# A change to a kernel

A Trainium2 kernel in Tile for eight cores. Each change is traced through the code before it is run; then its result is given, and at the end why.

## The inputs

From the reference program:

~~~python
kernel_name = 'mk_decoder_postln_d1_seqx_r8_c1697f'
~~~

The reference program's inputs, by name, type and shape, before any split over the cores:

~~~text
x: bfloat16 [8, 128, 128]
ctx_1024: bfloat16 [8, 128, 128]
mask_BxS2_ff0: bfloat16 [8, 128]
L0_attn_gate_w: bfloat16 [128, 1, 7]
L0_attn_gate_b: bfloat16 [128]
L0_attn_cand_w: bfloat16 [128, 1, 7]
L0_attn_cand_b: bfloat16 [128]
L0_attn_log_decay: bfloat16 [128]
L0_attn_out_w: bfloat16 [128, 128]
L0_attn_out_b: bfloat16 [128]
L0_attn_norm_w: bfloat16 [128]
L0_xattn_Wq: bfloat16 [128, 128]
L0_xattn_bq: bfloat16 [128]
L0_xattn_Wk: bfloat16 [128, 128]
L0_xattn_bk: bfloat16 [128]
L0_xattn_Wv: bfloat16 [128, 128]
L0_xattn_bv: bfloat16 [128]
L0_xattn_Wp: bfloat16 [128, 128]
L0_xattn_bp: bfloat16 [128]
L0_ffn_router_gate: bfloat16 [8, 128]
L0_ffn_w_gate: bfloat16 [8, 512, 128]
L0_ffn_router_up: bfloat16 [8, 128]
L0_ffn_w_up: bfloat16 [8, 512, 128]
L0_ffn_router_down: bfloat16 [8, 512]
L0_ffn_w_down: bfloat16 [8, 128, 512]
~~~

## The kernel

This version passes the check below.

~~~python
import math
import ml_dtypes
import numpy as np
from concourse import mybir
F32 = mybir.dt.float32
BF = mybir.dt.bfloat16
F16 = mybir.dt.float16
ALU = mybir.AluOpType
ACTF = mybir.ActivationFunctionType
AX = mybir.AxisListType
ET = mybir.EngineType
CAP = 3.3895e38
RMS_EPS = 1.1920929e-07
LN_EPS = 1e-05
C3 = ("core_a", "core_b", "hbm")
def input_shard_spec():
    return {
        "x": (C3, None, None),
        "ctx_1024": (C3, None, None),
        "mask_BxS2_ff0": (C3, None),
    }
def kernel(tc, ins, outs):
    nc = tc.nc
    out = outs[0]
    P = 128
    H = 16
    r = np.arange(P)
    d = r[None, :] - r[:, None]
    parts = [np.where(d > 0, -CAP, CAP), np.where(d < 0, -CAP, CAP), (r[:, None] % 32 // 8 == np.arange(4)[None, :]), (r[:, None] % 32 == np.arange(16)[None, :])]
    cst = nc.inline_tensor(np.concatenate([np.asarray(a, np.float32) for a in parts], axis=1).astype(ml_dtypes.bfloat16), name="consts")
    with tc.sbuf_pool(name="c", bufs=1) as cp, tc.psum_pool(name="ps", bufs=8) as pp:
        def T(name, shape, dt=BF):
            return cp.tile(shape, dt, name=name)
        def PS(shape, dt=F32):
            return pp.tile(shape, dt, name="bank", tag="bank")
        xTp = T("xTp", [P, 160])
        xs_ = T("x_s", [P, P]); ctx = T("ctx", [P, P]); ow = T("ow", [P, P])
        con = T("con", [P, 2 * P + 20]); sel = T("sel", [P, 16], F16); idt = T("idt", [P, 2 * P]); onb = T("onb", [P, P])
        gw = T("gw", [P, 7]); cw = T("cw", [P, 7])
        gbr = T("gbr", [1, P]); cbr = T("cbr", [1, P])
        bvb = T("bvb", [P, P]); bqc = T("bqc", [P, 1]); bqf = T("bqf", [P, 1], F32)
        ldec = T("ldec", [P, 1]); bk = T("bk", [P, 1]); obc = T("obc", [P, 1]); nwc = T("nwc", [P, 1]); bpl = T("bpl", [P, 1])
        wq = T("wq", [P, P]); wk = T("wk", [P, P]); wv = T("wv", [P, P]); wp = T("wp", [P, P])
        mcol = T("mcol", [P, 1]); mrow = T("mrow", [P, P])
        rgu = T("rgu", [16, P]); rdn = T("rdn", [8, 512])
        wg = [T("wg%d" % i, [P, 1024]) for i in range(4)]
        wu = [T("wu%d" % i, [P, 1024]) for i in range(4)]
        wd = [T("wd%d" % i, [P, 4, 512]) for i in range(2)]
        I = {k: v[tuple(slice(None) for _ in v.shape)] for k, v in ins.items()}
        row = lambda a: a.unsqueeze(0)
        col = lambda a: a.unsqueeze(1)
        sp, pool = nc.sync.dma_start, nc.gpsimd.dma_start
        ident = idt[:, 0:P]; cen = idt[:, P:2 * P]
        capq, capk = (con[:, P * i:P * i + P] for i in range(2))
        hm = con[:, 2 * P:2 * P + 4]
        bI = lambda t, n: t.unsqueeze(1).to_broadcast([P, n, P])
        bW = lambda w, lo, n: w[:, lo:lo + n].unsqueeze(2).to_broadcast([P, n, P])
        SC = 1.0 / (8.0 ** 0.5)
        with tc.manual_schedule():
            sp(out=xs_[:], in_=I["x"][0])
            nc.scalar.preload_act_table_set("exp_and_others")
            sp(out=gw[:], in_=I["L0_attn_gate_w"].rearrange("d o k -> d (o k)"))
            sp(out=cw[:], in_=I["L0_attn_cand_w"].rearrange("d o k -> d (o k)"))
            sp(out=ow[:], in_=I["L0_attn_out_w"])
            sp(out=nwc[:], in_=col(I["L0_attn_norm_w"]))
            sp(out=wq[:], in_=I["L0_xattn_Wq"])
            sp(out=obc[:], in_=col(I["L0_attn_out_b"]))
            sp(out=ctx[:], in_=I["ctx_1024"][0])
            sp(out=wk[:], in_=I["L0_xattn_Wk"])
            sp(out=bk[:], in_=col(I["L0_xattn_bk"]))
            sp(out=mcol[:], in_=I["mask_BxS2_ff0"].rearrange("o s -> s o"))
            sp(out=wp[:], in_=I["L0_xattn_Wp"])
            sp(out=rgu[0:8, :], in_=I["L0_ffn_router_gate"])
            sp(out=rgu[8:16, :], in_=I["L0_ffn_router_up"])
            sp(out=bpl[:], in_=col(I["L0_xattn_bp"]))
            sp(out=bqc[:], in_=col(I["L0_xattn_bq"]))
            for i in range(4):
                nc.sync.dma_start_transpose(out=wg[i][:], in_=I["L0_ffn_w_gate"][2 * i:2 * i + 2].rearrange("e i h -> (e i) h"))
            for i in range(4):
                nc.sync.dma_start_transpose(out=wu[i][:], in_=I["L0_ffn_w_up"][2 * i:2 * i + 2].rearrange("e i h -> (e i) h"))
            for i in range(2):
                nc.sync.dma_start_transpose(out=wd[i][:], in_=I["L0_ffn_w_down"][4 * i:4 * i + 4].rearrange("e h i -> (e h) i"))
            nc.vector.memset(onb[:], 1.0)
            nc.gpsimd.affine_select(out=ident, in_=onb[:], pattern=[[1, P]], compare_op=ALU.is_equal, fill=0.0, base=0, channel_multiplier=-1)
            pool(out=gbr[:], in_=row(I["L0_attn_gate_b"]))
            pool(out=cbr[:], in_=row(I["L0_attn_cand_b"]))
            pool(out=con[:], in_=cst[:, :])
            pool(out=ldec[:], in_=col(I["L0_attn_log_decay"]))
            wz = T("wz", [P, 512])
            nc.vector.memset(wz[:], 0.0)
            nc.vector.memset(xTp[:, 0:16], 0.0)
            nc.vector.memset(xTp[:, 144:160], 0.0)
            ones = T("ones", [1, P]); halves = T("halves", [1, P])
            nhalf = T("nhalf", [P, 1], F32); epsq = T("epsq", [P, 1], F32)
            eps = T("eps", [P, 2], F32); epc = T("epc", [P, 2], F16)
            nc.vector.memset(ones[:], 1.0)
            nc.vector.memset(halves[:], 0.5)
            nc.vector.memset(nhalf[:], -0.5)
            nc.vector.memset(epsq[:], LN_EPS)
            nc.vector.memset(eps[:, 0:1], RMS_EPS)
            nc.vector.memset(eps[:, 1:2], LN_EPS)
            e0 = float(np.float16(math.sqrt(P * LN_EPS) * 0.99))
            nc.vector.memset(epc[:, 0:1], e0)
            nc.vector.memset(epc[:, 1:2], math.sqrt(P * LN_EPS - e0 * e0))
            v9 = T("v9", [P, H, 9])
            nc.vector.memset(v9[:, :, 8:9], 1.0)
            id16 = T("id16", [P, P], F16)
            nc.vector.tensor_copy(id16[:], ident)
            nc.vector.tensor_scalar(out=cen, in0=ident, scalar1=-1.0 / P, scalar2=None, op0=ALU.add)
            def warm(n, w_=512):
                w = PS([P, 512])
                for _ in range(n):
                    nc.tensor.matmul(w[:, 0:w_], lhsT=wz[:, 0:P], rhs=wz[:, 0:w_], start=True, stop=True)
            S = [None] * 4; st = [None] * 4
            def qmask(j):
                S[j] = PS([P, 4, P])
                nc.tensor.matmul(S[j][:], lhsT=ident, rhs=bI(cmq[:], 4), start=True, stop=False)
            def kmask(j):
                st[j] = PS([P, 4, P])
                nc.tensor.matmul(st[j][:], lhsT=ident, rhs=bI(cmk[:], 4), start=True, stop=False)
            def rsqrt(dst, src, mul, eps_, between=None):
                t = T(dst.name + "_t", [P, 1], F32)
                nc.scalar.activation(t[:], src, ACTF.Ln, scale=mul, bias=eps_)
                if between:
                    between()
                return nc.scalar.activation(dst[:], t[:], ACTF.Exp, scale=-0.5)
            warm(4)
            xtp = PS([P, P], BF)
            nc.tensor.transpose(xtp[:], xs_[:], ident)
            warm(1)
            gwh = T("gwh", [P, 7]); gwf = T("gwf", [P, 7], F32); cwf = T("cwf", [P, 7], F32); nwf = T("nwf", [P, 2], F32)
            dga = T("dga", [P, 4, P]); dgb = [T("dgb%d" % k, [P, P]) for k in range(3)]
            dca = T("dca", [P, 2, P]); dcb = T("dcb", [P, 4, P]); dcc = T("dcc", [P, P])
            xpT = T("xpT", [P, P], F16)
            owT = T("owT", [P, P]); ctxT = T("ctxT", [P, P]); own = T("own", [P, P], F16); inwc = T("inwc", [P, P], F16)
            xc = T("xc", [P, P], F32); xsq = T("xsq", [P, P], F32); ex2 = T("ex2", [P, 1], F32)
            wqc = T("wqc", [P, P], F16); wqn = T("wqn", [P, P], F16); owq = T("owq", [P, P], F16)
            bks = T("bks", [P, 1], F32); kT = T("kT", [P, P]); owTc = T("owTc", [P, P], F16)
            cmq = T("cmq", [P, P]); cmk = T("cmk", [P, P]); mcf = T("mcf", [P, 1], F32)
            tap = lambda k: xTp[:, 13 + k:13 + k + P]
            xT = xTp[:, 16:144]
            nc.vector.tensor_copy(xTp[:, 16:144], xtp[:])
            nc.vector.tensor_scalar(out=gwf[:], in0=gw[:], scalar1=0.5, scalar2=None, op0=ALU.mult)
            nc.vector.tensor_scalar(out=gwh[:], in0=gw[:], scalar1=0.5, scalar2=None, op0=ALU.mult)
            nc.vector.tensor_tensor(out=dga[:], in0=bI(ident, 4), in1=bW(gwh, 0, 4), op=ALU.mult)
            nc.vector.tensor_copy(cwf[:], cw[:])
            nc.vector.tensor_tensor(out=dca[:], in0=bI(ident, 2), in1=bW(cw, 4, 2), op=ALU.mult)
            nc.vector.tensor_copy(nwf[:, 0:1], nwc[:])
            nc.vector.tensor_copy(nwf[:, 1:2], obc[:])
            nc.vector.tensor_scalar(out=own[:], in0=ow[:], scalar1=nwf[:, 0:1], scalar2=0.5, op0=ALU.mult, op1=ALU.mult)
            nc.vector.tensor_scalar(out=xpT[:], in0=xtp[:], scalar1=nwf[:, 1:2], scalar2=None, op0=ALU.add)
            nc.vector.tensor_scalar(out=inwc[:], in0=cen, scalar1=nwf[:, 0:1], scalar2=None, op0=ALU.mult)
            nc.gpsimd.tensor_tensor(out=dcb[:], in0=bI(ident, 4), in1=bW(cw, 0, 4), op=ALU.mult)
            pool(out=mrow[:], in_=I["mask_BxS2_ff0"].to_broadcast([P, P]))
            pool(out=wv[:], in_=I["L0_xattn_Wv"])
            pool(out=bvb[:], in_=row(I["L0_xattn_bv"]).to_broadcast([P, P]))
            for k in range(3):
                nc.scalar.activation(dgb[k][:], ident, ACTF.Copy, scale=gwf[:, 4 + k:5 + k])
            nc.scalar.activation(dcc[:], ident, ACTF.Copy, scale=cwf[:, 6:7])
            conv = PS([P, 2, P]); xcp = PS([P, P]); trp = PS([P, P], BF); trc = PS([P, P], BF); wcp = PS([P, P]); ocp = PS([P, P])
            nc.tensor.matmul(conv[:, 0, :], lhsT=gbr[:], rhs=halves[:], start=True, stop=False)
            nc.tensor.matmul(conv[:, 1, :], lhsT=cbr[:], rhs=ones[:], start=False, stop=False)
            cv = lambda t, l, k, stop=False: nc.tensor.matmul(conv[:, t, :], lhsT=l, rhs=tap(k), start=False, stop=stop)
            nc.tensor.matmul(xcp[:], lhsT=xT, rhs=cen, start=True, stop=True)
            warm(1)
            cv(0, dgb[0][:], 4)
            cv(0, dgb[1][:], 5)
            for k in range(4):
                cv(0, dga[:, k, :], k)
            cv(0, dgb[2][:], 6)
            for k in range(4):
                cv(1, dcb[:, k, :], k)
            for k in range(2):
                cv(1, dca[:, k, :], 4 + k)
            cv(1, dcc[:], 6, True)
            nc.tensor.transpose(trp[:], ow[:], ident)
            nc.tensor.matmul(wcp[:], lhsT=cen, rhs=wq[:], start=True, stop=True)
            nc.tensor.transpose(trc[:], ctx[:], ident)
            nc.tensor.matmul(ocp[:], lhsT=own[:], rhs=cen, start=True, stop=True)
            decay = T("decay", [P, 1], F32); exe = T("exe", [P, 1], F32)
            nc.scalar.activation(xsq[:], xcp[:], ACTF.Square, accum_out=ex2[:])
            nc.scalar.activation(exe[:], ex2[:], ACTF.Copy, scale=1.0 / P, bias=LN_EPS)
            nc.scalar.activation(decay[:], ldec[:], ACTF.Exp)
            nc.scalar.copy(xc[:], xcp[:])
            th = T("th", [P, 2, P], F32)
            nc.scalar.activation(th[:], conv[:], ACTF.Tanh)
            nc.scalar.preload_act_table_set("natural_log_exp_and_others")
            nc.vector.tensor_scalar(out=owT[:], in0=trp[:], scalar1=0.5, scalar2=None, op0=ALU.mult)
            nc.vector.tensor_copy(wqc[:], wcp[:])
            kp = PS([P, P])
            awx = PS([P, 2, P]); awp = awx[:, 0, :]; xwp = awx[:, 1, :]
            nc.tensor.matmul(awp, lhsT=own[:], rhs=wqc[:], start=True, stop=True)
            nc.tensor.matmul(xwp, lhsT=xT, rhs=wqc[:], start=True, stop=True)
            gated = T("gated", [P, P], F32)
            nc.vector.scalar_tensor_tensor(out=gated[:], in0=th[:, 0, :], scalar=1.0, in1=th[:, 1, :], op0=ALU.add, op1=ALU.mult)
            nc.vector.tensor_copy(owTc[:], ocp[:])
            hT = T("hT", [P, P])
            nc.vector.tensor_tensor_scan(out=hT[:], data0=decay[:].to_broadcast([P, P]), data1=gated[:], initial=0.0, op0=ALU.mult, op1=ALU.add)
            nc.vector.tensor_copy(ctxT[:], trc[:])
            nc.vector.tensor_scalar(out=bks[:], in0=bk[:], scalar1=SC, scalar2=None, op0=ALU.mult)
            nc.vector.tensor_tensor(out=cmq[:], in0=capq, in1=mrow[:], op=ALU.min)
            ya = PS([P, P]); yb = PS([P, P])
            nc.tensor.matmul(ya[:], lhsT=xpT[:], rhs=ident, start=True, stop=False)
            nc.tensor.matmul(yb[:], lhsT=xpT[:], rhs=inwc[:], start=True, stop=False)
            nc.tensor.matmul(ya[:], lhsT=hT[:], rhs=owT[:], start=False, stop=True)
            nc.tensor.matmul(yb[:], lhsT=hT[:], rhs=owTc[:], start=False, stop=True)
            nc.tensor.matmul(kp[:], lhsT=wk[:], rhs=ctxT[:], start=True, stop=True)
            qmask(0)
            qmask(1)
            qmask(2)
            rwp = PS([P, 16 + P], BF); rtp = rwp[:, 0:16]; wpTp = rwp[:, 16:16 + P]
            rT = T("rT", [P, 17]); wpT = T("wpT", [P, P], F32); rc = T("rc", [P, 17], F32)
            nc.tensor.transpose(rtp, rgu[:], ident[0:16, 0:16])
            nc.tensor.transpose(wpTp, wp[:], ident)
            xW = T("xW", [P, P], F16)
            sq = T("sq", [P, P], F32); ss = T("ss", [P, 1], F32); rr = T("rr", [P, 1], F32)
            nc.scalar.activation(sq[:], ya[:], ACTF.Square, accum_out=ss[:])
            rsqrt(rr, ss[:], 1.0 / P, eps[:, 0:1], lambda: nc.scalar.copy(mcf[:], mcol[:]))
            nc.scalar.copy(owq[:], awp)
            nc.scalar.copy(xW[:], xwp)
            ync = T("ync", [P, P], F32)
            scr = T("scr", [P, P], F32); scr2 = T("scr2", [P, P], F32)
            c2 = T("c2", [P, 1], F32); d2 = T("d2", [P, 1], F32)
            nc.vector.scalar_tensor_tensor(out=scr[:], in0=yb[:], scalar=2.0 / P, in1=xc[:], op0=ALU.mult, op1=ALU.mult, accum_out=d2[:])
            nc.vector.tensor_copy(ync[:], yb[:])
            nc.vector.tensor_scalar(out=wqn[:], in0=wqc[:], scalar1=nwf[:, 0:1], scalar2=None, op0=ALU.mult)
            nc.vector.scalar_tensor_tensor(out=scr2[:], in0=yb[:], scalar=1.0 / P, in1=ync[:], op0=ALU.mult, op1=ALU.mult, accum_out=c2[:])
            nc.scalar.copy(rT[:, 0:16], rtp)
            nc.scalar.copy(rT[:, 16:17], bpl[:])
            nc.scalar.copy(wpT[:], wpTp)
            v1 = T("v1", [P, 1], F32); rs1 = T("rs1", [P, 1], F32)
            nc.vector.tensor_scalar(out=cmk[:], in0=capk, scalar1=mcf[:], scalar2=None, op0=ALU.min)
            nc.vector.tensor_scalar(out=v1[:], in0=c2[:], scalar1=rr[:], scalar2=d2[:], op0=ALU.mult, op1=ALU.add)
            nc.vector.tensor_scalar(out=kT[:], in0=kp[:], scalar1=SC, scalar2=bks[:], op0=ALU.mult, op1=ALU.add)
            qw = T("qw", [P, P], F16)
            k16 = T("k16", [P, 4, P])
            nc.gpsimd.tensor_tensor(out=k16[:], in0=bI(kT[:], 4), in1=bW(hm, 0, 4), op=ALU.mult)
            nc.gpsimd.tensor_copy(sel[:], con[:, 2 * P + 4:2 * P + 20])
            pool(out=rdn[:], in_=I["L0_ffn_router_down"])
            rcp = PS([P, 17]); ywp = PS([P, P]); vp = PS([P, P])
            nc.tensor.matmul(ywp[:], lhsT=xpT[:], rhs=wqn[:], start=True, stop=False)
            nc.tensor.matmul(ywp[:], lhsT=hT[:], rhs=owq[:], start=False, stop=True)
            nc.tensor.matmul(rcp[:], lhsT=cen, rhs=rT[:], start=True, stop=True)
            nc.tensor.matmul(vp[:], lhsT=ctxT[:], rhs=wv[:], start=True, stop=True)
            kmask(0)
            kmask(1)
            wrp = PS([P, 16]); wrh = T("wrh", [P, 16], F16); wrl = T("wrl", [P, 16], F16)
            nc.vector.scalar_tensor_tensor(out=qw[:], in0=ywp[:], scalar=rr[:], in1=xW[:], op0=ALU.mult, op1=ALU.add)
            wsum = T("wsum", [P, 1], F32); wpc = T("wpc", [P, P], F16)
            nc.vector.tensor_reduce(out=wsum[:], in_=wp[:], axis=AX.X, op=ALU.add)
            rsqrt(rs1, v1[:], rr[:], exe[:], lambda: nc.scalar.copy(rc[:], rcp[:]))
            nc.scalar.copy(bqf[:], bqc[:])
            nc.scalar.preload_act_table_set("exp_and_others")
            dr = T("dr", [P, P], F16)
            nc.vector.tensor_scalar(out=dr[:], in0=ident, scalar1=rs1[:], scalar2=None, op0=ALU.mult)
            nc.vector.tensor_tensor(out=v9[:, :, 0:8], in0=vp[:].rearrange("p (h c) -> p h c", c=8), in1=bvb[:].rearrange("p (h c) -> p h c", c=8), op=ALU.add)
            nm = [T("nm%d" % j, [P, 4]) for j in range(4)]
            pT = [T("pT%d" % j, [P, 4, P]) for j in range(4)]
            qp = PS([P, P])
            nc.tensor.matmul(qp[:], lhsT=qw[:], rhs=dr[:], start=True, stop=True)
            nc.tensor.matmul(wrp[:], lhsT=wpT[:], rhs=rc[:, 0:16], start=True, stop=True)
            qmask(3)
            qT = T("qT", [P, P])
            nc.vector.tensor_scalar(out=qT[:], in0=qp[:], scalar1=bqf[:], scalar2=None, op0=ALU.add)
            z1 = T("z1", [P, P], F32); x1 = T("x1", [P, P], F16)
            nc.vector.scalar_tensor_tensor(out=z1[:], in0=ync[:], scalar=rr[:], in1=xc[:], op0=ALU.mult, op1=ALU.add)
            nc.vector.tensor_copy(wrh[:], wrp[:])
            nc.vector.tensor_tensor(out=wrl[:], in0=wrp[:], in1=wrh[:], op=ALU.subtract)
            def kq(groups):
                for hh in range(4):
                    for j in groups:
                        g = slice(32 * j, 32 * j + 32)
                        nc.tensor.matmul(st[j][:, hh, :], lhsT=k16[g, hh, :], rhs=qT[g, :], start=False, stop=False)
            def scores(j):
                g = slice(32 * j, 32 * j + 32)
                nc.tensor.matmul(S[j][:], lhsT=qT[g, :], rhs=k16[g, :, :], start=False, stop=True)
            def expo(j):
                for hh in range(4):
                    nc.tensor.matmul(st[j][:, hh, :], lhsT=nm[j][:, hh:hh + 1].to_broadcast([P, P]), rhs=ident, start=False, stop=(hh == 3))
                nc.scalar.activation(pT[j][:], st[j][:], ACTF.Exp)
            rec = T("rec", [P, H], F32); on = T("on", [P, H, 8], F16)
            def attend(j):
                t = av[j // 3]
                for hh in range(4):
                    h = 4 * j + hh
                    nc.tensor.matmul(t[:, h % 12, :], lhsT=pT[j][:, hh, :], rhs=v9[:, h, :], start=True, stop=True)
            def normalise(lo, n, t):
                nc.vector.reciprocal(rec[:, lo:lo + n], t[:, :, 8])
                nc.vector.tensor_tensor(out=on[:, lo:lo + n, :], in0=t[:, :, 0:8], in1=rec[:, lo:lo + n].unsqueeze(2).to_broadcast([P, n, 8]), op=ALU.mult)
            for j in range(4):
                scores(j)
            kmask(2)
            kmask(3)
            kq(range(4))
            for j in range(4):
                nc.vector.tensor_reduce(out=nm[j][:], in_=S[j][:], axis=AX.X, op=ALU.max, negate=True)
            expo(0)
            warm(1)
            expo(1)
            warm(1)
            expo(2)
            warm(1)
            nc.vector.tensor_scalar(out=x1[:], in0=z1[:], scalar1=rs1[:], scalar2=None, op0=ALU.mult)
            nc.vector.scalar_tensor_tensor(out=wpc[:], in0=wsum[:].to_broadcast([P, P]), scalar=-1.0 / P, in1=wp[:], op0=ALU.mult, op1=ALU.add)
            expo(3)
            av = [PS([P, 12, 9]), PS([P, 4, 9])]
            x1Tp = PS([P, P], F16); x1T = T("x1T", [P, P], F16)
            nc.tensor.transpose(x1Tp[:], x1[:], id16[:])
            for j in range(3):
                attend(j)
            normalise(0, 12, av[0])
            pr = lambda a: a.rearrange("f (t i) -> f t i", i=4)
            po = lambda a: a.rearrange("f (i t) -> f t i", i=4)
            nc.scalar.activation(po(x1T[:]), pr(x1Tp[:]), ACTF.Identity, bias=rc[:, 16:17])
            attend(3)
            normalise(12, 4, av[1])
            z2 = PS([P, P + 4]); z2t = PS([P, P]); lg = PS([P, 2, 8]); lgf = lg[:].rearrange("p r e -> p (r e)")
            nc.tensor.matmul(z2[:, 0:P], lhsT=x1T[:], rhs=id16[:], start=True, stop=False)
            nc.tensor.matmul(z2[:, P:P + 2], lhsT=id16[:], rhs=epc[:], start=False, stop=False)
            nc.tensor.matmul(z2t[:], lhsT=id16[:], rhs=x1T[:], start=True, stop=False)
            nc.tensor.matmul(lgf, lhsT=x1T[:], rhs=rT[:, 0:16], start=True, stop=False)
            oTp = PS([P, P], F16); oT = T("oT", [P, P], F16)
            nc.tensor.transpose(oTp[:], on[:].rearrange("p h c -> p (h c)"), id16[:])
            nc.vector.tensor_copy(po(oT[:]), pr(oTp[:]))
            warm(1)
            nc.tensor.matmul(z2[:, 0:P], lhsT=oT[:], rhs=wpc[:], start=False, stop=True)
            nc.tensor.matmul(lgf, lhsT=oT[:], rhs=wrh[:], start=False, stop=False)
            nc.tensor.matmul(lgf, lhsT=oT[:], rhs=wrl[:], start=False, stop=True)
            nc.tensor.matmul(z2t[:], lhsT=wpc[:], rhs=oT[:], start=False, stop=True)
            rtd = PS([P, 32], BF); rTd = T("rTd", [P, 32])
            for c in range(4):
                nc.tensor.transpose(rtd[:, 8 * c:8 * c + 8], rdn[:, c * P:(c + 1) * P], ident[0:8, 0:8])
            warm(4)
            z2h = T("z2h", [P, P], F16)
            sq2 = T("sq2", [P, P + 2], F32); ss2 = T("ss2", [P, 1], F32); rsh = T("rsh", [P, 1], F32)
            nc.scalar.activation(sq2[:], z2[:, 0:P + 2], ACTF.Square, scale=2.0 / math.sqrt(P), accum_out=ss2[:])
            nc.gpsimd.tensor_tensor(out=rsh[:], in0=ss2[:], in1=nhalf[:], op=ALU.pow)
            nc.scalar.copy(z2h[:], z2t[:])
            m8 = T("m8", [P, 2, 8], F32); hs = T("hs", [P, 2, 1], F32); df = T("df", [P, 2, 8], F32)
            tr = T("tr", [P, 2, 8], F32); mk = T("mk", [P, 2, 8], F32); mkr = T("mkr", [P, 2, 8], F32); pm = T("pm", [P, 2, 8], F16)
            for r_ in range(2):
                nc.vector.max(out=m8[:, r_, :], in_=lg[:, r_, :])
            nc.vector.tensor_tensor(out=hs[:], in0=m8[:, :, 0:1], in1=m8[:, :, 1:2], op=ALU.add)
            nc.vector.tensor_tensor(out=mk[:], in0=lg[:], in1=m8[:, :, 1:2].to_broadcast([P, 2, 8]), op=ALU.is_ge)
            nc.vector.scalar_tensor_tensor(out=df[:], in0=lg[:], scalar=2.0, in1=hs[:].to_broadcast([P, 2, 8]), op0=ALU.mult, op1=ALU.subtract)
            nc.scalar.activation(tr[:], df[:], ACTF.Tanh, scale=rsh[:])
            nc.scalar.copy(rTd[:], rtd[:])
            nc.vector.tensor_scalar(out=mkr[:], in0=mk[:], scalar1=rsh[:], scalar2=None, op0=ALU.mult)
            nc.vector.scalar_tensor_tensor(out=pm[:], in0=tr[:], scalar=1.0, in1=mkr[:], op0=ALU.add, op1=ALU.mult)
            every = T("every", [P // 4, 8, 4 * P])
            with tc.collective(replica_groups=[list(range(8))], shared_outs=[every[:]], sems=1) as cc:
                gp = [PS([P, 2, P]) for _ in range(2)]
                tg = T("tg", [P, 4, P], F32); sg = T("sg", [P, 4, P], F32)
                xeT = {}
                def scale(lo, n, cB):
                    x = T("xe%d" % lo, [P, n, P], F16)
                    for q in range(n):
                        xeT[lo + q] = x[:, q, :]
                    nc.vector.tensor_tensor(out=x[:], in0=cB[:], in1=bI(z2h[:], n), op=ALU.mult)
                def expand(lo, n):
                    cB = PS([P, n, P])
                    for q in range(n):
                        i = lo + q
                        nc.tensor.matmul(cB[:, q, :], lhsT=pm[:, i // 8, i % 8:i % 8 + 1].to_broadcast([P, P]), rhs=id16[:], start=True, stop=True)
                    scale(lo, n, cB)
                wsl = lambda w, e, c: w[e // 2][:, (e % 2) * 512 + c * P:(e % 2) * 512 + (c + 1) * P]
                def gate(lo, n):
                    for e in range(lo, lo + n):
                        for c in range(4):
                            nc.tensor.matmul(gp[c // 2][:, c % 2, :], lhsT=wsl(wg, e, c), rhs=xeT[e], start=(e == 0 and c % 2 == 0), stop=(e == 7 and c % 2 == 1))
                for (lo, n) in ((0, 1), (1, 1), (2, 2), (4, 4)):
                    expand(lo, n)
                pmTp = PS([P, P]); pmT = T("pmT", [P, P], F16); pmr = T("pmr", [P, 8, 16], F16)
                nc.scalar.copy(pmr[:], pm[:].rearrange("p r e -> p (r e)").unsqueeze(1).to_broadcast([P, 8, 16]))
                nc.tensor.matmul(pmTp[:], lhsT=pmr[:].rearrange("p k e -> p (k e)"), rhs=id16[:], start=True, stop=True)
                nc.scalar.copy(pmT[:], pmTp[:])
                x2f = T("x2f", [P, P], F32)
                gate(0, 2)
                cBs = [PS([P, 2, P]) for _ in range(4)]
                for q in range(2):
                    for b in range(4):
                        i = 8 + 2 * b + q; g = slice(32 * b, 32 * b + 32)
                        nc.tensor.matmul(cBs[b][:, q, :], lhsT=sel[g, i:i + 1].to_broadcast([32, P]), rhs=pmT[g, :], start=True, stop=True)
                for b in range(4):
                    scale(8 + 2 * b, 2, cBs[b])
                gate(2, 2)
                gate(4, 4)
                nc.vector.tensor_scalar(out=x2f[:], in0=z2[:, 0:P], scalar1=rsh[:], scalar2=2.0, op0=ALU.mult, op1=ALU.mult)
                for b in range(2):
                    h2 = slice(2 * b, 2 * b + 2)
                    nc.scalar.activation(tg[:, h2, :], gp[b][:], ACTF.Tanh, scale=0.5)
                    nc.vector.scalar_tensor_tensor(out=sg[:, h2, :], in0=tg[:, h2, :], scalar=1.0, in1=gp[b][:], op0=ALU.add, op1=ALU.mult)
                nc.scalar.preload_act_table_set("natural_log_exp_and_others")
                it = [T("it%d" % c, [P, P]) for c in range(4)]
                u = [PS([P, P]) for c in range(4)]
                for c in range(4):
                    for e in range(4):
                        nc.tensor.matmul(u[c][:], lhsT=wsl(wu, e, c), rhs=xeT[8 + e], start=(e == 0), stop=False)
                for c in range(4):
                    for e in range(4, 8):
                        nc.tensor.matmul(u[c][:], lhsT=wsl(wu, e, c), rhs=xeT[8 + e], start=False, stop=(e == 7))
                    nc.vector.scalar_tensor_tensor(out=it[c][:], in0=u[c][:], scalar=0.5, in1=sg[:, c, :], op0=ALU.mult, op1=ALU.mult)
                dA = PS([P, 4, P]); dC = PS([P, 2, P]); dB = [PS([P, P]) for _ in range(2)]; lgd = PS([P, 8])
                def downA(c):
                    nc.tensor.matmul(dA[:], lhsT=it[c][:], rhs=wd[0][:, c, :], start=(c == 0), stop=(c == 3))
                for c in range(2):
                    downA(c)
                for c in range(4):
                    nc.tensor.matmul(lgd[:], lhsT=it[c][:], rhs=rTd[:, 8 * c:8 * c + 8], start=(c == 0), stop=(c == 3))
                downA(2)
                downA(3)
                for c in range(4):
                    nc.tensor.matmul(dC[:], lhsT=it[c][:], rhs=wd[1][:, c, 0:256], start=(c == 0), stop=(c == 3))
                for i in range(2):
                    for c in range(4):
                        nc.tensor.matmul(dB[i][:], lhsT=it[c][:], rhs=wd[1][:, c, 256 + P * i:256 + P * i + P], start=(c == 0), stop=(c == 3))
                m8d = T("m8d", [P, 8], F32); nmd = T("nmd", [P, 1], F32); exd = T("exd", [P, 8], F32); pd = T("pd", [P, 8], F32)
                nc.vector.tensor_reduce(out=nmd[:], in_=lgd[:], axis=AX.X, op=ALU.max, negate=True)
                nc.vector.max(out=m8d[:], in_=lgd[:])
                nc.scalar.activation(exd[:], lgd[:], ACTF.Exp, bias=nmd[:])
                sd = T("sd", [P, 1], F32); nv = T("nv", [P, 1], F32)
                nc.vector.scalar_tensor_tensor(out=pd[:], in0=lgd[:], scalar=m8d[:, 1:2], in1=exd[:], op0=ALU.is_ge, op1=ALU.mult, accum_out=sd[:])
                ep3 = T("ep3", [P, 1], F32); x2s = T("x2s", [P, P], F16)
                nc.gpsimd.tensor_tensor(out=x2s[:], in0=x2f[:], in1=sd[:].to_broadcast([P, P]), op=ALU.mult)
                nc.gpsimd.tensor_tensor(out=nv[:], in0=sd[:], in1=epsq[:], op=ALU.mult)
                nc.gpsimd.tensor_tensor(out=ep3[:], in0=nv[:], in1=sd[:], op=ALU.mult)
                ddA = T("ddA", [P, 4, P]); ddC = [T("ddC%d" % e, [P, P]) for e in range(2)]; ddB = [T("ddB%d" % e, [P, P]) for e in range(2)]
                z3 = PS([P, P])
                nc.vector.tensor_tensor(out=ddA[:], in0=dA[:], in1=pd[:, 0:4].unsqueeze(2).to_broadcast([P, 4, P]), op=ALU.mult)
                for e in range(2):
                    nc.scalar.activation(ddC[e][:], dC[:, e, :], ACTF.Copy, scale=pd[:, 4 + e:5 + e])
                nc.scalar.activation(ddB[0][:], dB[0][:], ACTF.Copy, scale=pd[:, 6:7])
                nc.vector.tensor_scalar(out=ddB[1][:], in0=dB[1][:], scalar1=pd[:, 7:8], scalar2=None, op0=ALU.mult)
                nc.tensor.matmul(z3[:], lhsT=id16[:], rhs=x2s[:], start=True, stop=False)
                nc.tensor.matmul(z3[:], lhsT=ident, rhs=ddC[0][:], start=False, stop=False)
                for e in range(4):
                    nc.tensor.matmul(z3[:], lhsT=ident, rhs=ddA[:, e, :], start=False, stop=False)
                nc.tensor.matmul(z3[:], lhsT=ident, rhs=ddC[1][:], start=False, stop=False)
                for e in range(2):
                    nc.tensor.matmul(z3[:], lhsT=ident, rhs=ddB[e][:], start=False, stop=(e == 1))
                st3 = T("st3", [P, 6], F32); mv3 = T("mv3", [P, 2], F32); rs3 = T("rs3", [P, 1], F32)
                nc.vector.bn_stats(out=st3[:], in_=z3[:])
                nc.vector.bn_aggr(out=mv3[:], in_=st3[:])
                rsqrt(rs3, mv3[:, 1:2], 1.0, ep3[:])
                o = T("o", [P, P]); zc = T("zc", [P, P], F32)
                nc.vector.tensor_scalar(out=zc[:], in0=z3[:], scalar1=mv3[:, 0:1], scalar2=None, op0=ALU.subtract)
                nc.vector.tensor_scalar(out=o[:], in0=zc[:], scalar1=rs3[:], scalar2=None, op0=ALU.mult)
                (recv,) = cc.sems
                for i in range(4):
                    cc.remote_dma_broadcast_einops(every[:, :, P * i:P * i + P], o[32 * i:32 * i + 32, :], remote_sem=recv, repeat="R p f -> S p R f")
                cc.wait_inc(recv, 64, acquire=[every[:]])
        nc.sync.dma_start(out=out.rearrange("b (t i) d -> t b (i d)", i=4), in_=every[:])
~~~

## The check

Each version is built for the chip and then run in the instruction-level simulator with its race detector on. The run must end, and the outputs must be finite and agree with the reference within bounds. A version can fail by a data race, a semaphore race, a deadlock, NaN or inf, wrong values, a read of memory that it has not written, or a refusal by the build. The simulator fills memory that was never written with NaN and refuses most reads of bytes that still belong to an earlier tile. Tile gives a tile its slot at its first write; tiles of one tag take their slots in the order in which the code first writes them, while other ready work may be reordered; a deadlock over slots is found when the kernel is built. The race detector takes semaphore waits and drains, with what follows from them, as order. Queue order serves between TensorE's matmuls and transposes, except in the row-tile case below; on another engine it does not order a compute instruction's write after an earlier compute instruction's read, whatever the distance. It also counts as data races, when nothing orders them, two engines on one PSUM bank and 32-partition quadrant, reads included; two matmuls from different row tiles of one tiling mode into one bank and quadrant; and two Pool instructions in which different Q7 cores both read or both write the same 16 partitions, the cores being counted from each operand's start partition. A wait on an engine's compute instruction covers its earlier compute instructions. Most reads of SBUF or PSUM bytes last written under another tensor's name are refused, padding included.

## Change 1, to the kernel above

~~~diff
--- before.py
+++ after.py
@@ -37,7 +37,7 @@
         xs_ = T("x_s", [P, P]); ctx = T("ctx", [P, P]); ow = T("ow", [P, P])
         con = T("con", [P, 2 * P + 20]); sel = T("sel", [P, 16], F16); idt = T("idt", [P, 2 * P]); onb = T("onb", [P, P])
         gw = T("gw", [P, 7]); cw = T("cw", [P, 7])
-        gbr = T("gbr", [1, P]); cbr = T("cbr", [1, P])
+        gbc = T("gbc", [P, 1]); cbc = T("cbc", [P, 1]); gcb = T("gcb", [P, 2], F32)
         bvb = T("bvb", [P, P]); bqc = T("bqc", [P, 1]); bqf = T("bqf", [P, 1], F32)
         ldec = T("ldec", [P, 1]); bk = T("bk", [P, 1]); obc = T("obc", [P, 1]); nwc = T("nwc", [P, 1]); bpl = T("bpl", [P, 1])
         wq = T("wq", [P, P]); wk = T("wk", [P, P]); wv = T("wv", [P, P]); wp = T("wp", [P, P])
@@ -68,10 +68,10 @@
             sp(out=ctx[:], in_=I["ctx_1024"][0])
             sp(out=wk[:], in_=I["L0_xattn_Wk"])
             sp(out=bk[:], in_=col(I["L0_xattn_bk"]))
+            sp(out=rgu[0:8, :], in_=I["L0_ffn_router_gate"])
+            sp(out=rgu[8:16, :], in_=I["L0_ffn_router_up"])
             sp(out=mcol[:], in_=I["mask_BxS2_ff0"].rearrange("o s -> s o"))
             sp(out=wp[:], in_=I["L0_xattn_Wp"])
-            sp(out=rgu[0:8, :], in_=I["L0_ffn_router_gate"])
-            sp(out=rgu[8:16, :], in_=I["L0_ffn_router_up"])
             sp(out=bpl[:], in_=col(I["L0_xattn_bp"]))
             sp(out=bqc[:], in_=col(I["L0_xattn_bq"]))
             for i in range(4):
@@ -82,19 +82,16 @@
                 nc.sync.dma_start_transpose(out=wd[i][:], in_=I["L0_ffn_w_down"][4 * i:4 * i + 4].rearrange("e h i -> (e h) i"))
             nc.vector.memset(onb[:], 1.0)
             nc.gpsimd.affine_select(out=ident, in_=onb[:], pattern=[[1, P]], compare_op=ALU.is_equal, fill=0.0, base=0, channel_multiplier=-1)
-            pool(out=gbr[:], in_=row(I["L0_attn_gate_b"]))
-            pool(out=cbr[:], in_=row(I["L0_attn_cand_b"]))
+            pool(out=gbc[:], in_=col(I["L0_attn_gate_b"]))
+            pool(out=cbc[:], in_=col(I["L0_attn_cand_b"]))
             pool(out=con[:], in_=cst[:, :])
             pool(out=ldec[:], in_=col(I["L0_attn_log_decay"]))
             wz = T("wz", [P, 512])
             nc.vector.memset(wz[:], 0.0)
             nc.vector.memset(xTp[:, 0:16], 0.0)
             nc.vector.memset(xTp[:, 144:160], 0.0)
-            ones = T("ones", [1, P]); halves = T("halves", [1, P])
             nhalf = T("nhalf", [P, 1], F32); epsq = T("epsq", [P, 1], F32)
             eps = T("eps", [P, 2], F32); epc = T("epc", [P, 2], F16)
-            nc.vector.memset(ones[:], 1.0)
-            nc.vector.memset(halves[:], 0.5)
             nc.vector.memset(nhalf[:], -0.5)
             nc.vector.memset(epsq[:], LN_EPS)
             nc.vector.memset(eps[:, 0:1], RMS_EPS)
@@ -124,11 +121,11 @@
                 if between:
                     between()
                 return nc.scalar.activation(dst[:], t[:], ACTF.Exp, scale=-0.5)
-            warm(4)
+            warm(3)
             xtp = PS([P, P], BF)
             nc.tensor.transpose(xtp[:], xs_[:], ident)
             warm(1)
-            gwh = T("gwh", [P, 7]); gwf = T("gwf", [P, 7], F32); cwf = T("cwf", [P, 7], F32); nwf = T("nwf", [P, 2], F32)
+            gwf = T("gwf", [P, 7], F32); cwf = T("cwf", [P, 7], F32); nwf = T("nwf", [P, 2], F32)
             dga = T("dga", [P, 4, P]); dgb = [T("dgb%d" % k, [P, P]) for k in range(3)]
             dca = T("dca", [P, 2, P]); dcb = T("dcb", [P, 4, P]); dcc = T("dcc", [P, P])
             xpT = T("xpT", [P, P], F16)
@@ -140,15 +137,16 @@
             tap = lambda k: xTp[:, 13 + k:13 + k + P]
             xT = xTp[:, 16:144]
             nc.vector.tensor_copy(xTp[:, 16:144], xtp[:])
-            nc.vector.tensor_scalar(out=gwf[:], in0=gw[:], scalar1=0.5, scalar2=None, op0=ALU.mult)
-            nc.vector.tensor_scalar(out=gwh[:], in0=gw[:], scalar1=0.5, scalar2=None, op0=ALU.mult)
-            nc.vector.tensor_tensor(out=dga[:], in0=bI(ident, 4), in1=bW(gwh, 0, 4), op=ALU.mult)
+            nc.vector.tensor_copy(gwf[:], gw[:])
+            nc.vector.tensor_tensor(out=dga[:], in0=bI(ident, 4), in1=bW(gw, 0, 4), op=ALU.mult)
             nc.vector.tensor_copy(cwf[:], cw[:])
             nc.vector.tensor_tensor(out=dca[:], in0=bI(ident, 2), in1=bW(cw, 4, 2), op=ALU.mult)
             nc.vector.tensor_copy(nwf[:, 0:1], nwc[:])
             nc.vector.tensor_copy(nwf[:, 1:2], obc[:])
             nc.vector.tensor_scalar(out=own[:], in0=ow[:], scalar1=nwf[:, 0:1], scalar2=0.5, op0=ALU.mult, op1=ALU.mult)
             nc.vector.tensor_scalar(out=xpT[:], in0=xtp[:], scalar1=nwf[:, 1:2], scalar2=None, op0=ALU.add)
+            nc.vector.tensor_scalar(out=gcb[:, 0:1], in0=gbc[:], scalar1=0.5, scalar2=None, op0=ALU.mult)
+            nc.vector.tensor_copy(gcb[:, 1:2], cbc[:])
             nc.vector.tensor_scalar(out=inwc[:], in0=cen, scalar1=nwf[:, 0:1], scalar2=None, op0=ALU.mult)
             nc.gpsimd.tensor_tensor(out=dcb[:], in0=bI(ident, 4), in1=bW(cw, 0, 4), op=ALU.mult)
             pool(out=mrow[:], in_=I["mask_BxS2_ff0"].to_broadcast([P, P]))
@@ -157,61 +155,53 @@
             for k in range(3):
                 nc.scalar.activation(dgb[k][:], ident, ACTF.Copy, scale=gwf[:, 4 + k:5 + k])
             nc.scalar.activation(dcc[:], ident, ACTF.Copy, scale=cwf[:, 6:7])
-            conv = PS([P, 2, P]); xcp = PS([P, P]); trp = PS([P, P], BF); trc = PS([P, P], BF); wcp = PS([P, P]); ocp = PS([P, P])
-            nc.tensor.matmul(conv[:, 0, :], lhsT=gbr[:], rhs=halves[:], start=True, stop=False)
-            nc.tensor.matmul(conv[:, 1, :], lhsT=cbr[:], rhs=ones[:], start=False, stop=False)
-            cv = lambda t, l, k, stop=False: nc.tensor.matmul(conv[:, t, :], lhsT=l, rhs=tap(k), start=False, stop=stop)
+            conv = [PS([P, P]) for _ in range(2)]
+            xcp = PS([P, P]); trp = PS([P, P], BF); trc = PS([P, P], BF); wcp = PS([P, P]); ocp = PS([P, P])
             nc.tensor.matmul(xcp[:], lhsT=xT, rhs=cen, start=True, stop=True)
             warm(1)
-            cv(0, dgb[0][:], 4)
-            cv(0, dgb[1][:], 5)
-            for k in range(4):
-                cv(0, dga[:, k, :], k)
-            cv(0, dgb[2][:], 6)
-            for k in range(4):
-                cv(1, dcb[:, k, :], k)
-            for k in range(2):
-                cv(1, dca[:, k, :], 4 + k)
-            cv(1, dcc[:], 6, True)
+            def taps(t, ls):
+                for n, (l, k) in enumerate(ls):
+                    nc.tensor.matmul(conv[t][:], lhsT=l, rhs=tap(k), start=(n == 0), stop=(n == 6))
+            taps(0, [(dgb[0][:], 4)] + [(dga[:, k, :], k) for k in range(4)] + [(dgb[1][:], 5), (dgb[2][:], 6)])
+            taps(1, [(dca[:, k, :], 4 + k) for k in range(2)] + [(dcb[:, k, :], k) for k in range(4)] + [(dcc[:], 6)])
             nc.tensor.transpose(trp[:], ow[:], ident)
+            nc.tensor.matmul(ocp[:], lhsT=own[:], rhs=cen, start=True, stop=True)
             nc.tensor.matmul(wcp[:], lhsT=cen, rhs=wq[:], start=True, stop=True)
             nc.tensor.transpose(trc[:], ctx[:], ident)
-            nc.tensor.matmul(ocp[:], lhsT=own[:], rhs=cen, start=True, stop=True)
             decay = T("decay", [P, 1], F32); exe = T("exe", [P, 1], F32)
             nc.scalar.activation(xsq[:], xcp[:], ACTF.Square, accum_out=ex2[:])
             nc.scalar.activation(exe[:], ex2[:], ACTF.Copy, scale=1.0 / P, bias=LN_EPS)
             nc.scalar.activation(decay[:], ldec[:], ACTF.Exp)
             nc.scalar.copy(xc[:], xcp[:])
             th = T("th", [P, 2, P], F32)
-            nc.scalar.activation(th[:], conv[:], ACTF.Tanh)
+            nc.scalar.activation(th[:, 0, :], conv[0][:], ACTF.Tanh, scale=0.5, bias=gcb[:, 0:1])
+            nc.scalar.activation(th[:, 1, :], conv[1][:], ACTF.Tanh, bias=gcb[:, 1:2])
             nc.scalar.preload_act_table_set("natural_log_exp_and_others")
             nc.vector.tensor_scalar(out=owT[:], in0=trp[:], scalar1=0.5, scalar2=None, op0=ALU.mult)
-            nc.vector.tensor_copy(wqc[:], wcp[:])
             kp = PS([P, P])
             awx = PS([P, 2, P]); awp = awx[:, 0, :]; xwp = awx[:, 1, :]
-            nc.tensor.matmul(awp, lhsT=own[:], rhs=wqc[:], start=True, stop=True)
-            nc.tensor.matmul(xwp, lhsT=xT, rhs=wqc[:], start=True, stop=True)
+            nc.vector.tensor_copy(owTc[:], ocp[:])
             gated = T("gated", [P, P], F32)
             nc.vector.scalar_tensor_tensor(out=gated[:], in0=th[:, 0, :], scalar=1.0, in1=th[:, 1, :], op0=ALU.add, op1=ALU.mult)
-            nc.vector.tensor_copy(owTc[:], ocp[:])
             hT = T("hT", [P, P])
             nc.vector.tensor_tensor_scan(out=hT[:], data0=decay[:].to_broadcast([P, P]), data1=gated[:], initial=0.0, op0=ALU.mult, op1=ALU.add)
+            nc.vector.tensor_copy(wqc[:], wcp[:])
             nc.vector.tensor_copy(ctxT[:], trc[:])
-            nc.vector.tensor_scalar(out=bks[:], in0=bk[:], scalar1=SC, scalar2=None, op0=ALU.mult)
-            nc.vector.tensor_tensor(out=cmq[:], in0=capq, in1=mrow[:], op=ALU.min)
             ya = PS([P, P]); yb = PS([P, P])
             nc.tensor.matmul(ya[:], lhsT=xpT[:], rhs=ident, start=True, stop=False)
             nc.tensor.matmul(yb[:], lhsT=xpT[:], rhs=inwc[:], start=True, stop=False)
             nc.tensor.matmul(ya[:], lhsT=hT[:], rhs=owT[:], start=False, stop=True)
             nc.tensor.matmul(yb[:], lhsT=hT[:], rhs=owTc[:], start=False, stop=True)
+            nc.tensor.matmul(awp, lhsT=own[:], rhs=wqc[:], start=True, stop=True)
+            nc.tensor.matmul(xwp, lhsT=xT, rhs=wqc[:], start=True, stop=True)
             nc.tensor.matmul(kp[:], lhsT=wk[:], rhs=ctxT[:], start=True, stop=True)
             qmask(0)
-            qmask(1)
-            qmask(2)
             rwp = PS([P, 16 + P], BF); rtp = rwp[:, 0:16]; wpTp = rwp[:, 16:16 + P]
             rT = T("rT", [P, 17]); wpT = T("wpT", [P, P], F32); rc = T("rc", [P, 17], F32)
             nc.tensor.transpose(rtp, rgu[:], ident[0:16, 0:16])
+            qmask(1)
             nc.tensor.transpose(wpTp, wp[:], ident)
+            qmask(2)
             xW = T("xW", [P, P], F16)
             sq = T("sq", [P, P], F32); ss = T("ss", [P, 1], F32); rr = T("rr", [P, 1], F32)
             nc.scalar.activation(sq[:], ya[:], ACTF.Square, accum_out=ss[:])
@@ -223,6 +213,8 @@
             c2 = T("c2", [P, 1], F32); d2 = T("d2", [P, 1], F32)
             nc.vector.scalar_tensor_tensor(out=scr[:], in0=yb[:], scalar=2.0 / P, in1=xc[:], op0=ALU.mult, op1=ALU.mult, accum_out=d2[:])
             nc.vector.tensor_copy(ync[:], yb[:])
+            nc.vector.tensor_tensor(out=cmq[:], in0=capq, in1=mrow[:], op=ALU.min)
+            nc.vector.tensor_scalar(out=bks[:], in0=bk[:], scalar1=SC, scalar2=None, op0=ALU.mult)
             nc.vector.tensor_scalar(out=wqn[:], in0=wqc[:], scalar1=nwf[:, 0:1], scalar2=None, op0=ALU.mult)
             nc.vector.scalar_tensor_tensor(out=scr2[:], in0=yb[:], scalar=1.0 / P, in1=ync[:], op0=ALU.mult, op1=ALU.mult, accum_out=c2[:])
             nc.scalar.copy(rT[:, 0:16], rtp)
~~~

### Trace

1. The diff, in its order.
 - Tiles `gbr`/`cbr` [1,P] become `gbc`/`cbc` [P,1], plus `gcb` [P,2] F32.
 - The `rgu` loads move ahead of `mcol` and `wp` on the SP queue.
 - The Pool DMAs now load bias columns; `ones` and `halves` and their memsets go.
 - `warm(4)` becomes `warm(3)`.
 - `gwh` goes, `gwf` becomes a plain copy, `dga` uses `gw`, and `gcb` is written by two Vector ops.
 - `conv` becomes two banks filled by `taps`; `ocp` moves ahead of `wcp`.
 - Tanh splits into two activations with scale and bias.
 - `wqc` is copied after the scan; `awp`/`xwp` matmuls follow `ya`/`yb`.
 - `bks` and `cmq` leave their place ahead of `ya`; `qmask(1)` and `qmask(2)` are interleaved with the two transposes.
 - `cmq` and `bks` reappear after the copy into `ync`.

2. Bias path. `gbc` and `cbc` are each [128,1] BF, loaded by DMA from `col(...)`, 128 partitions of one element. `gcb[:, 0:1]` takes 0.5·`gbc` and `gcb[:, 1:2]` takes `cbc`, both written on Vector ahead of the Tanh lines in the text. Column 0 is read as `bias=gcb[:, 0:1]`, column 1 as `bias=gcb[:, 1:2]`. Every byte of both has a writer before its reader. The Trainium skill's ScalarE page allows bias as a [128,1] pointer operand, so the form is legal.

3. Does the gate keep its value? Before, the bank held Σ(0.5·w)·x + 0.5·b. Now it holds Σw·x, and the instruction forms tanh(0.5·Σ + 0.5·b). The two agree. The candidate was Σw·x + b and is now tanh(Σ + b). `gwf` feeds only `dgb` with factor 1, and `dga` uses `gw` with factor 1, so no tap keeps the old half. The channel sits on the output partition, since lhsT is diagonal, so a per-partition bias is right.

4. Tap coverage. For t=0 the pairs are 4, 0, 1, 2, 3, 5, 6: seven pairs, n from 0 to 6. n=0 has start=True and n=6 has stop=True. For t=1 they are 4, 5, 0, 1, 2, 3, 6, again seven. Each group now owns its bank, so neither start clears the other's bits. `dca[:, k, :]` at k=0 holds tap 4 through `bW(cw, 4, 2)`, which matches index 4+k.

5. Removed names. `ones`, `halves`, `gwh`, `gbr` and `cbr` had readers only in the bias matmuls, in `dga`, and in the loads now replaced. No later line names them.

6. PSUM slots in first-write order: w, `xtp`, w, `xcp`, w, `conv[0]`, `conv[1]`, `trp`, `ocp`, `wcp`, `trc`, `ya`, `yb`, `awx`, `kp`, `S[0]`, `rwp`, `S[1]`, `S[2]`. By `ocp` the early warm banks have no reader left to come. Before `ya` the readers of `xcp`, both convs, `trp`, `ocp`, `wcp` and `trc` are all earlier in the text. From `ya` to `S[2]` the live set is `ya`, `yb`, `awx`, `kp`, `S[0]`, `rwp`, `S[1]`, `S[2]`: eight banks in eight slots. The next first write is `ywp`, after the reads of `ya` and `yb`. The space closes.

7. Moved `wqc`. Its writer `nc.vector.tensor_copy(wqc[:], wcp[:])` stands after the scan. The readers are the `awp` and `xwp` matmuls, now below `ya`/`yb`, and `wqn`, later still. The write stays first in the text. The scalar copies into `owq` and `xW` come after both matmuls.

8. Moved `owTc` and `ctxT`. `owTc` is copied from `ocp` before the `yb` matmul that reads it. `ctxT` is copied from `trc` before `kp`. Both keep writer before reader.

9. Moved `bks`. The new line is beside `cmq`, after `ync`. Its only reader is `nc.vector.tensor_scalar(out=kT[:], in0=kp[:], scalar1=SC, scalar2=bks[:]...)`, several lines below. This one closes.

10. Moved `cmq`. Is each reader still behind the writer? `qmask` is `S[j] = PS([P, 4, P])` followed by a matmul with `rhs=bI(cmq[:], 4)`. It is a Python function whose matmul is emitted at the call. The calls, in changed text order, are:
 - `qmask(0)` right after the `kp` matmul;
 - `qmask(1)` after the `rtp` transpose;
 - `qmask(2)` after the `wpTp` transpose;
 - `qmask(3)` much later, after `wrp`.
The only write of `cmq` is `nc.vector.tensor_tensor(out=cmq[:], in0=capq, in1=mrow[:], op=ALU.min)`. It now follows `xW`, the `ss` activation, `rsqrt(rr, ...)`, the scalar copies, the `d2` op and the copy into `ync`. All of these stand below `qmask(2)`.

11. Could the dependency tracking still place the write first? Read-after-write edges come from a tile's access history at the moment each instruction is traced. At `qmask(0)` the history of `cmq` is empty, so the matmul gets no wait on Vector. When the write is traced, it finds three earlier reads and gains a write-after-read edge: it must follow them. The order is therefore fixed as reads first, on every schedule. The surrounding `tc.manual_schedule()` offers no move of a Vector write ahead of its recorded readers.

12. Could the bytes hold something earlier? `cmq = T("cmq", [P, P])` comes from pool `c` with bufs=1, under its own name, and the text has no other writer: no memset and no DMA. The 128x128 BF region is unwritten when `qmask(0)` streams it, and the simulator fills such memory with NaN. Through the identity lhsT it would spread into all four 128-column blocks of `S[0]`, then of `S[1]` and `S[2]`. `qmask(3)` alone would see proper values. `cmk` is not hit the same way, since `kmask(0)` is called after its write.

13. SP order: `rgu` ahead of `mcol` and `wp` alters only arrival times. `mcol` is read by the copy into `mcf`, `wp` by its transpose, both far below in the text, so those edges exist.

14. Weighing. Biases, taps, banks and the other moves hold. One fault remains and is certain on any schedule: `qmask(0)`, `qmask(1)` and `qmask(2)` read `cmq` with no write under that name before them. The write is ordered behind the reads rather than racing them, so a data race is the less likely first report. NaN would be its consequence, met after the read itself. The forecast is a read of never-written memory at `qmask(0)`.

Verdict before the run: it reads memory that it has not written, or goes out of bounds (chance of passing: 3 in 100).

### Result

The version read memory that it had not written, or went out of bounds.

~~~text
concourse.bass_interp.WorkerFailure: Worker process crashed during simulation: 1 (exit code 1), 2 (exit code 1), 3 (exit code 1), 4 (exit code 1), 5 (exit code 1), 6 (exit code 1), 7 (exit code 1), 8 (exit code 1)
Worker 1 raised RuntimeError: Attempt to read data for sbuf tensor cmq_225 (id: 76) accessed memory that's uninitialized
(The other workers' errors are in this exception's `raised`, and on stderr.)
~~~

## Trying a fix

Steps 10 to 12 found this fault: the uninitialized `cmq_225` in worker 1's RuntimeError is the `cmq` tile that `qmask(0)` streams. The `ALU.min` write has to be traced above that call; beside the `ctxT` copy it also precedes `qmask(1)` and `qmask(2)`, while `bks` may stay moved.

~~~diff
--- before.py
+++ after.py
@@ -188,4 +188,5 @@
             nc.vector.tensor_copy(wqc[:], wcp[:])
             nc.vector.tensor_copy(ctxT[:], trc[:])
+            nc.vector.tensor_tensor(out=cmq[:], in0=capq, in1=mrow[:], op=ALU.min)
             ya = PS([P, P]); yb = PS([P, P])
             nc.tensor.matmul(ya[:], lhsT=xpT[:], rhs=ident, start=True, stop=False)
@@ -214,5 +215,4 @@
             nc.vector.scalar_tensor_tensor(out=scr[:], in0=yb[:], scalar=2.0 / P, in1=xc[:], op0=ALU.mult, op1=ALU.mult, accum_out=d2[:])
             nc.vector.tensor_copy(ync[:], yb[:])
-            nc.vector.tensor_tensor(out=cmq[:], in0=capq, in1=mrow[:], op=ALU.min)
             nc.vector.tensor_scalar(out=bks[:], in0=bk[:], scalar1=SC, scalar2=None, op0=ALU.mult)
             nc.vector.tensor_scalar(out=wqn[:], in0=wqc[:], scalar1=nwf[:, 0:1], scalar2=None, op0=ALU.mult)
~~~

All four `qmask` matmuls now find the write of `cmq` in its history and wait for Vector. The inputs `con` and `mrow` are loaded above the new place, and the write uses no PSUM, so the eight slots are untouched. The risk left is a second fault in the conv split, the bias columns or the bank order, which the first report could have hidden; the count of taps and banks found none. Chance of passing: 93 in 100.

The patched version passed the check.

The pass confirms the fault's place and that the bias columns, `taps`, the bank order and the moved `bks` pass beside the restored write; the patched version was not run on a chip. The patch cures the fault. It gives up one part of the change: `cmq` again precedes the `d2` operation and the `ync` copy in Vector's order. Directly above `qmask(0)` would be another place for the write.

## Why change 1 failed

The rule comes from the check and from Tile's tracing: most reads of SBUF bytes that nothing has written are refused, the `qmask` matmul's among them, and a read waits only for writes traced before it. Before the change, the minimum into the mask tile stood above the first matmul into `ya`, and so above every `qmask` call.

A chip would be exposed too (not run). By the code, leftover bytes enter `S[0]` to `S[2]`, whose maxima become `nm`, the exponent's shift. A finite shift cancels in the division by the row sum, but a large or NaN one makes the exponentials vanish, overflow or turn NaN. Whether a given run goes wrong depends on what the SBUF held.

The trace in hindsight. The forecast was right, and by the real cause. Step 10 decided it, with steps 11 and 12, which hold. The result settles that the unwritten read is reported rather than NaN or a race. The pass of the patched version, which keeps the other edits, agrees with the closings of the bias, tap, bank and move steps. Step 11's remark on `tc.manual_schedule()` rests on builder behaviour that the printed code does not show. Step 8 is wrong to call `ctxT` moved: the diff leaves its copy in place, and only lines around it move. Its order of writer before reader holds.

To carry over. When a write is moved later in a Tile kernel, find every reader, including those inside small helper functions, and compare the write with each place where the helper is called, since a reader traced first gets no wait on that write.
